# A change to a kernel

A Trainium2 kernel in Tile. Each change is traced through the code before it is run; then its result is given, and at the end why.

## The inputs

The reference program's inputs, by name, type and shape:

~~~text
x: float32 [8, 512, 256]
ctx_1024: float32 [8, 512, 256]
L0_attn_w_qkv: float32 [256, 768]
L0_attn_w_proj: float32 [256, 256]
L0_xattn_Wq: float32 [256, 256]
L0_xattn_bq: float32 [256]
L0_xattn_Wk: float32 [256, 256]
L0_xattn_bk: float32 [256]
L0_xattn_Wv: float32 [256, 256]
L0_xattn_bv: float32 [256]
L0_xattn_Wo: float32 [256, 256]
L0_xattn_bo: float32 [256]
L0_ffn_wqkv: float32 [2, 256, 1536]
L0_ffn_q_scale: float32 [2, 64]
L0_ffn_k_scale: float32 [2, 64]
L0_ffn_wo: float32 [2, 512, 256]
L0_ffn_ln_g: float32 [2, 256]
L0_ffn_ln_b: float32 [2, 256]
L0_ffn_w1: float32 [2, 256, 1364]
L0_ffn_b1: float32 [2, 1364]
L0_ffn_w2: float32 [2, 682, 256]
L0_ffn_b2: float32 [2, 256]
~~~

## The kernel

This version passes the check below. Parts that the changes do not touch are left out, as marked.

~~~python
from contextlib import ExitStack
import concourse.bass as bass
import concourse.tile as tile
from concourse import mybir
from concourse.masks import make_identity
from concourse._compat import with_exitstack
F32 = mybir.dt.float32
F32R = mybir.dt.float32r
AF = mybir.ActivationFunctionType
ALU = mybir.AluOpType
AX = mybir.AxisListType
PSUM = bass.MemoryType.PSUM
DRAM = bass.MemoryType.DRAM
N = 512
D = 256
NW = 4
# ... lines 17 to 19 left out
def tile_decoder(
    ctx: ExitStack,
    tc: tile.TileContext,
    x, xT, ctxT,
# ... lines 24 to 28 left out
):
    nc = tc.nc
    B = x.shape[0]
    const = ctx.enter_context(tc.tile_pool(name="const", bufs=1))
    ident = const.tile([128, 128], F32, name="ident")
    make_identity(nc, ident)
    nhalf = const.tile([128, 16], F32, name="nhalf")
    nc.vector.memset(nhalf, -0.5)
    drp = ctx.enter_context(tc.tile_pool(name="drp", bufs=2, space=DRAM))
    dr1 = ctx.enter_context(tc.tile_pool(name="dr1", bufs=1, space=DRAM))
    NL = f_w1.shape[0]
    xd = [[dr1.tile([N, D], F32, name=f"xd{s}_{b}") for b in range(B)] for s in range(2 * NL + 2)]
    def tok(a):
# ... lines 42 to 47 stand in the diff
                mybir.DependencyInfo(mybir.DependencyClass.NoSync, mybir.DependencyReason.DATA),
                reason="order",
            )
        last[0] = r.ins.name
        return r
    def mm(out_, a, b_, start, stop):
        pin(nc.tensor.matmul(out_, a, b_, start=start, stop=stop))
    def mm3(out_, terms):
        n = len(terms)
        for i, (a, b_) in enumerate(terms):
            mm(out_, a, b_, i == 0, i == n - 1)
    def passes(ah, al, bh, bl):
        return [(ah, bh), (ah, bl), (al, bh)]
    def load_split(wp, stg, name, src, cols):
        h = wp.tile([128, 2, cols], F32R, name=name + "h", tag=name + "h")
        l = wp.tile([128, 2, cols], F32R, name=name + "l", tag=name + "l")
        v = src.rearrange("(c p) m -> p c m", p=128)
        for c in range(2):
            f = stg.tile([128, cols], F32, name="wst", tag="wst")
            nc.sync.dma_start(out=f, in_=v[:, c])
            nc.scalar.copy(h[:, c], f)
            nc.vector.tensor_tensor(l[:, c], f, h[:, c].bitcast(F32), ALU.subtract)
        return h, l
    def transpose_split(psp, tag, src, hi, lo):
        ps = psp.tile([128, 512], F32, name="trp", tag=tag)
        for w in range(NW):
            pin(nc.tensor.transpose(ps[:, w * 128:(w + 1) * 128], src[:, w, :], ident))
        nc.scalar.copy(hi, ps)
        nc.vector.tensor_tensor(lo, ps, hi.bitcast(F32), ALU.subtract)
    def layer_norm(sp, y, o):
        st = sp.tile([128, NW, 6], F32, name="lnst", tag="lnst")
        mv = sp.tile([128, NW, 2], F32, name="lnmv", tag="lnmv")
        for w in range(NW):
            nc.vector.bn_stats(st[:, w], y[:, w])
            nc.vector.bn_aggr(mv[:, w], st[:, w])
        rstd_scale(sp, mv, y, o)
    def rstd_of(sp, mv):
        rs = sp.tile([128, NW], F32, name="lnrs", tag="lnrs")
        nc.gpsimd.tensor_scalar(rs, mv[:, :, 1], EPS, None, ALU.add)
        nc.gpsimd.tensor_tensor(rs, rs, nhalf[:, :NW], ALU.pow)
        return rs
    def rstd_scale(sp, mv, y, o):
        rstd_apply(rstd_of(sp, mv), mv, y, o)
    def rstd_apply(rs, mv, y, o):
        for w in range(NW):
            nc.vector.tensor_scalar(
                o[:, w], y[:, w], mv[:, w, 0:1], rs[:, w:w + 1], ALU.subtract, ALU.mult
            )
    def merge(jobs):
        items = []
        for k, (g, n, t0, t1) in enumerate(jobs):
            for j in range(n):
                items.append((t0 + (t1 - t0) * (j + 0.5) / n, k, j))
        items.sort()
        for _, k, _ in items:
            next(jobs[k][0], None)
        for g, *_ in jobs:
            assert next(g, None) is None and g.gi_frame is None, g
    def attentions():
        with ExitStack() as es:
            wp = es.enter_context(tc.tile_pool(name="aw", bufs=1))
            stk = es.enter_context(tc.tile_pool(name="stk", bufs=1))
            stg = es.enter_context(tc.tile_pool(name="awst", bufs=1))
            p2 = es.enter_context(tc.tile_pool(name="ap2", bufs=2))
            p1 = es.enter_context(tc.tile_pool(name="ap1", bufs=1))
# ... lines 113 to 122 stand in the diff
            nc.vector.memset(zt, 0.0)
            ones = wp.tile([32, N], F32, name="ones")
            nc.vector.memset(ones, 1.0)
            dhs = [[dr1.tile([16, 64, N], F32, name=f"dh{j}_{i}") for i in range(2)]
                   for j in range(2)]
            for j in range(2):
                for d in dhs[j]:
                    nc.sync.dma_start(
                        out=d[:, 48:64].rearrange("h r n -> r h n"),
                        in_=zt[0:16].unsqueeze(1).to_broadcast([16, 16, N]),
                    )
                    if j:
                        nc.sync.dma_start(
                            out=d[:, 62:64].rearrange("h r n -> r h n"),
                            in_=ones[0:2].unsqueeze(1).to_broadcast([2, 16, N]),
# ... lines 138 to 140 left out
            for i in range(NST):
# ... lines 142 to 144 left out
                Qst.append(q)
                Kst.append(k)
            Vst = []
            for i in range(2):
                v = stk.tile([128, NW, 16, 32], F32, name=f"Vst{i}")
                nc.gpsimd.memset(v, 1.0)
                Vst.append(v)
            def load_weights(kind):
# ... lines 153 to 157 left out
                else:
                    h = wp.tile([128, 2, 512], F32R, name="wqkh1", tag="wqkh1")
                    l = wp.tile([128, 2, 512], F32R, name="wqkl1", tag="wqkl1")
                    for j, src in enumerate((c_wq, c_wk)):
                        v = src.rearrange("(c p) m -> p c m", p=128)
# ... lines 163 to 165 left out
                        nc.scalar.copy(hh, f)
                        nc.vector.tensor_tensor(
                            l[:, :, j * 256:(j + 1) * 256], f, hh.bitcast(F32), ALU.subtract
# ... lines 169 to 175 left out
                    bv = wp.tile([128, D], F32, name="bv")
                    nc.sync.dma_start(out=bv, in_=c_bv.to_broadcast([128, D]))
                    W["bv"] = bv
                    bo = wp.tile([128, D], F32, name="bo")
                    nc.sync.dma_start(out=bo, in_=c_bo.to_broadcast([128, D]))
                    W["bo"] = bo
                return W
            def from_dram_T(src, name):
                f = p1.tile([128, 2, N], F32, name="xTf", tag="xTf")
                nc.sync.dma_start(out=f, in_=src.rearrange("(c p) n -> p c n", p=128))
                h = p1.tile([128, 2, N], F32R, name=name + "h", tag=name + "h")
                l = p1.tile([128, 2, N], F32R, name=name + "l", tag=name + "l")
                nc.scalar.copy(h, f)
                nc.gpsimd.tensor_tensor(l, f, h.bitcast(F32), ALU.subtract)
# ... lines 190 to 195 left out
            def load_stage(i):
# ... lines 197 to 199 left out
                S = state(i)
                if kind == 0:
                    S["q"] = S["k"] = from_dram_T(xT[b], "xq")
                else:
                    S["k"] = from_dram_T(ctxT[b], "xk")
                    xr = p1.tile([128, NW, D], F32, name="xr", tag="xr")
                    nc.sync.dma_start(out=xr, in_=tok(xd[0][b]))
                    S["xr"] = xr
                yield
            def res_stage(i):
                S = St[i]
                kind, b = seq[i]
                r = p2.tile([128, NW, D], F32, name="res", tag="res")
                nc.sync.dma_start(out=r, in_=tok(x[b]) if kind == 0 else tok(xd[0][b]))
                S["res"] = r
                yield
                if kind == 1:
                    nc.gpsimd.tensor_tensor(
                        r, r, S["W"]["bo"].unsqueeze(1).to_broadcast([128, NW, D]), ALU.add
                    )
                yield
            def qk_stage(i):
                S = St[i]
                kind, b, W = S["kind"], S["b"], S["W"]
                wh, wl = W["qk"]
                for j in (1, 0):
                    if j == 0 and kind == 1:
                        xh = p1.tile([128, 2, N], F32R, name="xqh", tag="xqh")
                        xl = p1.tile([128, 2, N], F32R, name="xql", tag="xql")
                        for c in range(2):
                            transpose_split(
                                ps_m, "m", S["xr"][:, :, c * 128:(c + 1) * 128],
                                xh[:, c], xl[:, c],
                            )
                            yield
                        S["q"] = (xh, xl)
                    sh, sl = S["k"] if j else S["q"]
                    hi = p2.tile([128, 2, N], F32R, name="phi", tag="phi")
                    lo = p2.tile([128, 2, N], F32R, name="plo", tag="plo")
                    A = p1.tile([128, 2, N], F32, name="A", tag="A")
                    if kind == 0:
                        T2 = p1.tile([128, 2, N], F32, name="T2", tag="T2")
                    for e in range(2):
                        ps = ps_m.tile([128, N], F32, name="pqk", tag="m")
                        sl_ = slice(j * 256 + e * 128, j * 256 + e * 128 + 128)
                        t = []
                        for c in range(2):
                            t += passes(wh[:, c, sl_], wl[:, c, sl_], sh[:, c], sl[:, c])
                        mm3(ps, t)
                        if kind == 0:
                            nc.scalar.copy(A[:, e], ps)
                        else:
                            bb = W["bqk"][:, j * 2 + e:j * 2 + e + 1]
                            nc.scalar.activation(A[:, e], ps, AF.Identity, bias=bb)
                        yield
# ... lines 255 to 273 left out
            def v_stage(i):
                S = St[i]
                W = S["W"]
                kh, kl = S["k"]
                V = S["V"] = Vst[i % 2]
                vh, vl = W["v"]
                for w in range(NW):
                    ps = ps_m.tile([128, D], F32, name="pv", tag="m")
                    ts = slice(w * 128, w * 128 + 128)
# ... lines 283 to 286 left out
                    pv = ps.rearrange("p (h d) -> p h d", d=16)
# ... lines 288 to 309 left out
            def max_stage(k):
                Q, K = Qst[k % NST], Kst[k % NST]
                nm = sp.tile([128, 4, NW], F32, name="nm", tag="nm")
                for hh in range(4):
                    for qc in range(NW):
                        ps = ps_s.tile([128, N], F32, name="pss", tag="s")
# ... lines 316 to 330 left out
                for par in range(2):
                    nc.sync.dma_start(
                        out=Q[par * 64 + 62:par * 64 + 64].rearrange(
                            "p (g two) n -> p two g n", two=2
                        )[:, par].bitcast(F32),
                        in_=md[:, :, par],
                    )
                yield
            pend = []
            def pv_stage(k):
                i, qd = divmod(k, 4)
                S = St[i]
                scale = 0.25 if S["kind"] == 0 else 1.0
                Q, K = Qst[k % NST], Kst[k % NST]
                if qd % 2 == 0:
                    S["od", qd // 2] = drp.tile([2, 128, N], F32, name="od", tag="od")
                S["po", qd] = ps_o.tile([128, N], F32, name="po", tag="o")
                for kc in range(NW):
                    pts = []
                    for hh in range(4):
                        ps = ps_t.tile([128, N], F32, name="pst", tag="t")
                        mm(ps, K[:, hh // 2, kc * 128:kc * 128 + 128], Q[:, hh, :], True, True)
                        pt = ptp.tile([128, N], F32, name="pt", tag="pt")
                        nc.scalar.activation(pt, ps, AF.Exp, scale=scale)
                        pts.append(pt)
                        if hh < 3:
                            yield
                    if pend:
                        pend.pop()()
                    pend.append(lambda kc=kc, pts=pts: pv_mm(S, qd, kc, pts))
                    yield
            def flush():
                pend.pop()()
                yield
            def pv_mm(S, qd, kc, pts):
                po, V = S["po", qd], S["V"]
                for hh in (3, 0, 1, 2):
                    mm(
                        po[hh * 32:hh * 32 + 32, :], V[:, kc, qd * 4 + hh, :], pts[hh],
                        kc == 0, kc == NW - 1,
                    )
                if kc == NW - 1:
                    half = qd // 2
                    ob = p2.tile([128, N], F32, name="ob", tag="ob")
                    nc.scalar.copy(ob, po)
                    od = S["od", half]
                    nc.sync.dma_start(out=od[qd % 2], in_=ob)
                    if qd % 2 == 1:
                        odv = od.rearrange("g (h r) n -> (g h) r n", r=32)
                        sm = sp.tile([128, 32], F32, name="sm", tag="sm")
                        nc.sync.dma_start(
                            out=sm, in_=odv[:, 16].rearrange("h (j n) -> h j n", n=32)
                        )
                        OTr = p2.tile([128, N], F32, name="OTr", tag="OTr")
                        nc.sync.dma_start(out=OTr, in_=odv[:, 0:16])
                        S["nrm", half] = (sm, OTr)
            def norm_a(i, half):
                S = St[i]
                sm, OTr = S["nrm", half]
                rs = sp.tile([128, 32], F32, name="rs", tag="rs")
                nc.vector.reciprocal(rs, sm)
                rd = drp.tile([8, N], F32, name="rd", tag="rd")
                nc.sync.dma_start(out=rd.rearrange("h (j n) -> (h j) n", n=32), in_=rs)
                R = p2.tile([128, N], F32, name="R", tag="R")
                nc.sync.dma_start(out=R, in_=rd.unsqueeze(1).to_broadcast([8, 16, N]))
                S["R", half] = R
                yield
            def norm_b(i, half):
                S = St[i]
                sm, OTr = S["nrm", half]
                nc.gpsimd.tensor_tensor(OTr, OTr, S["R", half], ALU.mult)
                OTh = p1.tile([128, N], F32R, name="OTh", tag=f"OTh{half}")
                OTl = p1.tile([128, N], F32R, name="OTl", tag=f"OTl{half}")
                nc.scalar.copy(OTh, OTr)
                nc.gpsimd.tensor_tensor(OTl, OTr, OTh.bitcast(F32), ALU.subtract)
                S["OT", half] = (OTh, OTl)
                yield
            def end_stage(i):
                S = St[i]
                wh, wl = S["W"]["p"]
                y = S["res"]
                st = sp.tile([128, NW, 6], F32, name="lnst", tag="lnst")
                mv = sp.tile([128, NW, 2], F32, name="lnmv", tag="lnmv")
                for w in range(NW):
                    ps = ps_m.tile([128, D], F32, name="pp", tag="m")
                    ts = slice(w * 128, w * 128 + 128)
                    t = []
                    for half in range(2):
                        oh, ol = S["OT", half]
                        t += passes(oh[:, ts], ol[:, ts], wh[:, half], wl[:, half])
                    mm3(ps, t)
                    nc.vector.tensor_tensor(y[:, w], ps, y[:, w], ALU.add)
                    nc.vector.bn_stats(st[:, w], y[:, w])
                    nc.vector.bn_aggr(mv[:, w], st[:, w])
                    yield
                rs = rstd_of(sp, mv)
                yield
                rstd_apply(rs, mv, y, y)
                nc.sync.dma_start(out=tok(xd[S["kind"]][S["b"]]), in_=y)
                del St[i]
                yield
            seq = []
            for kind in range(2):
                for b in range(B):
                    seq.append((kind, b))
# ... lines 436 to 438 left out
            jobs = []
            for i in range(L):
                k = 4 * i
                jobs += [
# ... lines 443 to 448 left out
                for half in range(2):
                    jobs += [
# ... lines 451 to 453 left out
                for qd in range(4):
                    jobs += [
                        (fill_stage(k + qd), 1, k + qd - 2.6, k + qd - 2.6),
                        (max_stage(k + qd), 17, k + qd - 2.0, k + qd - 1.0),
                        (pv_stage(k + qd), 16, k + qd, k + qd + 1.0),
                    ]
            jobs.append((flush(), 1, 4 * L + 0.1, 4 * L + 0.1))
            merge(jobs)
    attentions()
    def local_attention(l):
        with ExitStack() as es:
            wp = es.enter_context(tc.tile_pool(name="lw", bufs=1))
# ... lines 466 to 473 stand in the diff
            wqh, wql = load_split(wp, stg, "fwqkv", f_wqkv[l], 1536)
            woh = wp.tile([128, 4, D], F32R, name="fwoh")
            wol = wp.tile([128, 4, D], F32R, name="fwol")
            f = stg.tile([128, 4, D], F32, name="wst3", tag="wst")
            nc.sync.dma_start(out=f, in_=f_wo[l].rearrange("(c p) m -> p c m", p=128))
            nc.scalar.copy(woh, f)
            nc.vector.tensor_tensor(wol, f, woh.bitcast(F32), ALU.subtract)
            mask = wp.tile([128, 2, 256], F32, name="mask")
            nc.sync.dma_start(out=mask, in_=t_mask.rearrange("t p n -> p t n"))
            xp = wp.tile([128, 4, NW, 64], F32, name="xp")
            nc.sync.dma_start(out=xp, in_=t_xp.rearrange("t (w p) d -> p t w d", p=128))
            qk = wp.tile([128, 4, 64], F32, name="qk")
            for j, s in enumerate((f_qs[l:l + 1], f_ks[l:l + 1])):
                nc.sync.dma_start(out=qk[:, 2 * j], in_=s.to_broadcast([128, 64]))
                nc.sync.dma_start(
                    out=qk[:, 2 * j + 1, 0:32], in_=s[:, 32:64].to_broadcast([128, 32])
                )
                nc.sync.dma_start(
                    out=qk[:, 2 * j + 1, 32:64], in_=s[:, 0:32].to_broadcast([128, 32])
                )
            for j in range(4):
# ... lines 495 to 630 stand in the diff
            wp = es.enter_context(tc.tile_pool(name="mw", bufs=1))
# ... lines 632 to 637 stand in the diff
            ps_o = es.enter_context(tc.tile_pool(name="mps_o", bufs=2, space=PSUM))
            NC1 = 11 * 128
            w1h = wp.tile([128, 2, NC1], F32R, name="w1h")
            w1l = wp.tile([128, 2, NC1], F32R, name="w1l")
            w1f = stg.tile([128, 2, NC1], F32, name="w1f")
            gb = wp.tile([128, 2, 2], F32, name="gb")
            nc.sync.dma_start(out=gb[:, 0], in_=f_g[l].rearrange("(c p) -> p c", p=128))
            nc.sync.dma_start(out=gb[:, 1], in_=f_b[l].rearrange("(c p) -> p c", p=128))
# ... lines 646 to 657 left out
            b2 = wp.tile([128, D], F32, name="b2")
            nc.sync.dma_start(out=b2, in_=f_b2[l:l + 1].to_broadcast([128, D]))
# ... lines 660 to 666 left out
            pb = ps_m.tile([128, 11], F32, name="pb", tag="m")
            for j in range(11):
                for c in range(2):
                    mm(
# ... lines 671 to 674 left out
            nc.vector.tensor_tensor(b1e, pb, b1, ALU.add)
            for c in range(2):
                nc.vector.tensor_scalar(w1f[:, c], w1f[:, c], gb[:, 0, c:c + 1], None, ALU.mult)
                nc.scalar.copy(w1h[:, c], w1f[:, c])
                nc.vector.tensor_tensor(w1l[:, c], w1f[:, c], w1h[:, c].bitcast(F32), ALU.subtract)
            w2h = wp.tile([128, 6, D], F32R, name="w2h")
            w2l = wp.tile([128, 6, D], F32R, name="w2l")
            w2f = stg.tile([128, 6, D], F32, name="w2f")
            nc.sync.dma_start(
                out=w2f[:, 0:5], in_=f_w2[l, 0:640].rearrange("(c p) m -> p c m", p=128)
            )
            nc.sync.dma_start(out=w2f[0:42, 5], in_=f_w2[l, 640:682])
            for rr, cc in ((slice(0, 128), slice(0, 5)), (slice(0, 42), slice(5, 6))):
                nc.scalar.copy(w2h[rr, cc], w2f[rr, cc])
# ... lines 689 to 698 stand in the diff
                nc.sync.dma_start(
# ... lines 700 to 705 stand in the diff
                for w in range(NW):
# ... lines 707 to 748 stand in the diff
                    )
# ... lines 750 to 776 stand in the diff
def layout(inputs):
    import numpy as np
    f = lambda a: np.ascontiguousarray(np.asarray(a))
    g = {k: np.asarray(v) for k, v in inputs.items()}
    perm = np.arange(256).reshape(16, 8, 2).transpose(2, 0, 1).reshape(-1)
    a = {}
    a["x"] = f(g["x"])
    a["xT"] = f(g["x"].transpose(0, 2, 1))
# ... lines 785 to 813 left out
    for m in (sc, 1.0 / sc):
        tb.append(np.concatenate([c * m, c * m], axis=1))
        tb.append(np.concatenate([-s * m, s * m], axis=1))
# ... lines 817 to 822 left out
_ARGS = ["x", "xT", "ctxT", "s_wqk", "s_wv", "s_wp", "c_wq", "c_wk", "c_wv", "c_wo", "c_bqk",
         "c_bv", "c_bo", "f_wqkv", "f_qs", "f_ks", "f_wo", "f_g", "f_b", "f_w1", "f_b1", "f_w2",
         "f_b2", "t_cs", "t_xp", "t_mask"]
def kernel(**inputs):
    import concourse.bacc as _bacc
    from concourse.bass_utils import run_bass_kernel_spmd as _run
    arrays = layout(inputs)
    nc = _bacc.Bacc("TRN2", target_bir_lowering=False, num_devices=1)
    args = []
    for n in _ARGS:
# ... lines 833 to 839 stand in the diff
~~~

## The check

Each version is built for the chip and then run in the instruction-level simulator with its race detector on. The run must end, and the outputs must be finite and agree with the reference within bounds. A version can fail by a data race, a semaphore race, a deadlock, NaN or inf, wrong values, a read of memory that it has not written, or a refusal by the build. The simulator fills memory that was never written with NaN and refuses most reads of bytes that still belong to an earlier tile. Tile gives a tile its slot at its first write; tiles of one tag take their slots in the order in which the code first writes them, while other ready work may be reordered; a deadlock over slots is found when the kernel is built.

## Change 1, to the kernel above

~~~diff
--- before.py
+++ after.py
@@ -42,6 +42,7 @@
         return a.rearrange("(w p) d -> p w d", p=128)
     last = [None]
     def pin(r):
+        return r
         if last[0] is not None:
             tc.add_manual_dep(
                 r.ins, last[0],
@@ -113,10 +114,10 @@
             ptp = es.enter_context(tc.tile_pool(name="ptp", bufs=8))
             p3 = es.enter_context(tc.tile_pool(name="ap3", bufs=3))
             sp = es.enter_context(tc.tile_pool(name="asm", bufs=3))
-            ps_s = es.enter_context(tc.tile_pool(name="ps_s", bufs=2, space=PSUM))
+            ps_s = es.enter_context(tc.tile_pool(name="ps_s", bufs=3, space=PSUM))
             ps_t = es.enter_context(tc.tile_pool(name="ps_t", bufs=3, space=PSUM))
             ps_o = es.enter_context(tc.tile_pool(name="ps_o", bufs=1, space=PSUM))
-            ps_m = es.enter_context(tc.tile_pool(name="ps_m", bufs=2, space=PSUM))
+            ps_m = es.enter_context(tc.tile_pool(name="ps_m", bufs=1, space=PSUM))
             cs = wp.tile([128, 2, N], F32, name="cs")
             nc.sync.dma_start(out=cs, in_=t_cs.rearrange("t p n -> p t n"))
             zt = wp.tile([32, N], F32, name="zt")
@@ -466,8 +467,11 @@
             stg = es.enter_context(tc.tile_pool(name="lwst", bufs=2))
             p2 = es.enter_context(tc.tile_pool(name="lp2", bufs=2))
             p3 = es.enter_context(tc.tile_pool(name="lp3", bufs=3))
-            sp = es.enter_context(tc.tile_pool(name="lsm", bufs=4))
-            ps_m = es.enter_context(tc.tile_pool(name="lps_m", bufs=3, space=PSUM))
+            p4 = es.enter_context(tc.tile_pool(name="lp4", bufs=4))
+            p6 = es.enter_context(tc.tile_pool(name="lp6", bufs=6))
+            sp = es.enter_context(tc.tile_pool(name="lsm", bufs=8))
+            ps_m = es.enter_context(tc.tile_pool(name="lps_m", bufs=2, space=PSUM))
+            ps_r = es.enter_context(tc.tile_pool(name="lps_r", bufs=1, space=PSUM))
             ps_s = es.enter_context(tc.tile_pool(name="lps_s", bufs=2, space=PSUM))
             ps_t = es.enter_context(tc.tile_pool(name="lps_t", bufs=2, space=PSUM))
             ps_o = es.enter_context(tc.tile_pool(name="lps_o", bufs=1, space=PSUM))
@@ -495,136 +499,195 @@
                 nc.gpsimd.tensor_tensor(
                     xp[:, j], xp[:, j], qk[:, j:j + 1].to_broadcast([128, NW, 64]), ALU.mult
                 )
-            for b in range(B):
-                xs = p2.tile([128, NW, D], F32, name="xs", tag="xs")
+            BS = {}
+            WS = {}
+            def x_stage(b):
+                S = BS[b] = {}
+                xs = p3.tile([128, NW, D], F32, name="xs", tag="xs")
                 nc.sync.dma_start(out=xs, in_=tok(xd[1 + 2 * l][b]))
-                x0h = p2.tile([128, N], F32R, name="x0h", tag="x0h")
-                x0l = p2.tile([128, N], F32R, name="x0l", tag="x0l")
-                x1h = p2.tile([128, N + 1], F32R, name="x1h", tag="x1h")
-                x1l = p2.tile([128, N + 1], F32R, name="x1l", tag="x1l")
-                nc.vector.memset(x1h[:, 0:1].bitcast(F32), 0.0)
-                nc.vector.memset(x1l[:, 0:1].bitcast(F32), 0.0)
-                transpose_split(ps_m, "m", xs[:, :, 0:128], x0h, x0l)
-                transpose_split(ps_m, "m", xs[:, :, 128:256], x1h[:, 1:], x1l[:, 1:])
-                kTh = p2.tile([128, 4, N], F32R, name="kTh", tag="kTh")
-                kTl = p2.tile([128, 4, N], F32R, name="kTl", tag="kTl")
-                V = p2.tile([128, NW, N], F32, name="V", tag="V")
-                for w in range(NW):
-                    ts = slice(w * 128, w * 128 + 128)
-                    qTh = p3.tile([128, 4, 128], F32R, name="qTh", tag="qTh")
-                    qTl = p3.tile([128, 4, 128], F32R, name="qTl", tag="qTl")
-                    for j in range(3):
-                        ps = ps_m.tile([128, N], F32, name="pqkv", tag="m")
-                        js = slice(j * 512, j * 512 + 512)
-                        t = passes(x0h[:, ts], x0l[:, ts], wqh[:, 0, js], wql[:, 0, js])
-                        t += passes(x1h[:, ts], x1l[:, ts], wqh[:, 1, js], wql[:, 1, js])
-                        mm3(ps, t)
-                        if j == 2:
-                            nc.scalar.copy(V[:, w], ps)
-                            continue
-                        sq = p2.tile([128, N], F32, name="sq", tag="sq")
-                        nc.scalar.activation(sq, ps, AF.Square)
-                        ss = sp.tile([128, 8], F32, name="ss", tag="ss")
-                        nc.vector.tensor_reduce(
-                            ss, sq.rearrange("p (h d) -> p h d", d=64), AX.X, ALU.add
-                        )
-                        nc.vector.tensor_scalar(ss, ss, 1e-24, None, ALU.max)
-                        rn = sp.tile([128, 8], F32, name="rn", tag="rn")
-                        nc.gpsimd.tensor_tensor(rn, ss, nhalf[:, :8], ALU.pow)
-                        qn = p2.tile([128, 8, 64], F32, name="qn", tag="qn")
-                        nc.vector.tensor_tensor(
-                            qn, ps.rearrange("p (h d) -> p h d", d=64),
-                            rn.unsqueeze(2).to_broadcast([128, 8, 64]), ALU.mult,
-                        )
-                        T2 = p2.tile([128, 8, 64], F32, name="rT2", tag="rT2")
-                        for a in range(2):
-                            nc.gpsimd.tensor_tensor(
-                                T2[:, :, a * 32:a * 32 + 32],
-                                qn[:, :, 32 - a * 32:64 - a * 32],
-                                xp[:, 2 * j + 1, w:w + 1, a * 32:a * 32 + 32].to_broadcast(
-                                    [128, 8, 32]
-                                ),
-                                ALU.mult,
-                            )
-                        T1 = p2.tile([128, 8, 64], F32, name="rT1", tag="rT1")
+                S["xs"] = xs
+                yield
+                t = [p2.tile([128, N + c], F32R, name=f"x{c}{r}", tag=f"x{c}{r}")
+                     for c in range(2) for r in "hl"]
+                nc.vector.memset(t[2][:, 0:1].bitcast(F32), 0.0)
+                nc.vector.memset(t[3][:, 0:1].bitcast(F32), 0.0)
+                S["xT"] = t
+                for c in range(2):
+                    transpose_split(
+                        ps_m, "m", xs[:, :, c * 128:c * 128 + 128],
+                        t[2 * c][:, c:], t[2 * c + 1][:, c:],
+                    )
+                    yield
+                S["k"] = [p2.tile([128, 4, N], F32R, name=f"kT{r}", tag=f"kT{r}") for r in "hl"]
+                S["V"] = p2.tile([128, NW, N], F32, name="V", tag="V")
+            def qkv_stage(i):
+                b, w = divmod(i, NW)
+                S = BS[b]
+                x0h, x0l, x1h, x1l = S["xT"]
+                ts = slice(w * 128, w * 128 + 128)
+                R = WS[i] = {}
+                for j in range(3):
+                    ps = ps_m.tile([128, N], F32, name="pqkv", tag="m")
+                    js = slice(j * 512, j * 512 + 512)
+                    t = passes(x0h[:, ts], x0l[:, ts], wqh[:, 0, js], wql[:, 0, js])
+                    t += passes(x1h[:, ts], x1l[:, ts], wqh[:, 1, js], wql[:, 1, js])
+                    mm3(ps, t)
+                    if j == 2:
+                        nc.scalar.copy(S["V"][:, w], ps)
+                        yield
+                        continue
+                    sq = p2.tile([128, N], F32, name="sq", tag="sq")
+                    nc.scalar.activation(sq, ps, AF.Square)
+                    ss = sp.tile([128, 8], F32, name="ss", tag="ss")
+                    nc.vector.tensor_reduce(
+                        ss, sq.rearrange("p (h d) -> p h d", d=64), AX.X, ALU.add
+                    )
+                    nc.vector.tensor_scalar(ss, ss, 1e-24, None, ALU.max)
+                    rn = sp.tile([128, 8], F32, name="rn", tag="rn")
+                    nc.gpsimd.tensor_tensor(rn, ss, nhalf[:, :8], ALU.pow)
+                    qn = p2.tile([128, 8, 64], F32, name="qn", tag="qn")
+                    nc.vector.tensor_tensor(
+                        qn, ps.rearrange("p (h d) -> p h d", d=64),
+                        rn.unsqueeze(2).to_broadcast([128, 8, 64]), ALU.mult,
+                    )
+                    T2 = p2.tile([128, 8, 64], F32, name="rT2", tag="rT2")
+                    for a in range(2):
                         nc.gpsimd.tensor_tensor(
-                            T1, qn, xp[:, 2 * j, w:w + 1].to_broadcast([128, 8, 64]), ALU.mult
-                        )
-                        nc.gpsimd.tensor_tensor(T1, T1, T2, ALU.add)
-                        pt = ps_t.tile([128, 4, 128], F32, name="ptr", tag="t")
-                        for g in range(4):
-                            nc.tensor.transpose(
-                                pt[:, g], T1[:, 2 * g:2 * g + 2].rearrange("p h d -> p (h d)"), ident
-                            )
-                        hi = qTh if j == 0 else kTh[:, :, ts]
-                        lo = qTl if j == 0 else kTl[:, :, ts]
-                        nc.scalar.copy(hi, pt)
-                        nc.vector.tensor_tensor(lo, pt, hi.bitcast(F32), ALU.subtract)
-                    nk = 128 if w == 0 else 256
-                    k0 = 0 if w == 0 else (w - 1) * 128
-                    ks = slice(k0, k0 + nk)
-                    P = p2.tile([128, 8, 256], F32, name="P", tag="P")
-                    sm = sp.tile([128, 8], F32, name="lsum", tag="lsum")
-                    for h0 in (0, 1, 4, 5):
-                        r = slice(h0 % 2 * 64, h0 % 2 * 64 + 64)
-                        heads = (h0, h0 + 2)
-                        ps = ps_s.tile([128, 2, 256], F32, name="pls", tag="s")
-                        for i, h in enumerate(heads):
-                            g = h // 2
-                            t = passes(qTh[r, g], qTl[r, g], kTh[r, g, ks], kTl[r, g, ks])
-                            mm3(ps[:, i, :nk], t)
-                        ms = p3.tile([128, 2, 256], F32, name="ms", tag="ms")
-                        n8 = sp.tile([128, 2], F32, name="n8", tag="n8")
-                        for i, h in enumerate(heads):
-                            nc.vector.tensor_tensor_reduce(
-                                ms[:, i, :nk], ps[:, i, :nk],
-                                mask[:, 0, 128:256] if w == 0 else mask[:, 0, :],
-                                1.0, -3.0e38, ALU.add, ALU.max, n8[:, i:i + 1],
-                            )
-                        nc.vector.tensor_scalar(n8, n8, -8.0, None, ALU.mult)
-                        for i, h in enumerate(heads):
-                            nc.scalar.activation(
-                                P[:, h, :nk], ms[:, i, :nk], AF.Exp,
-                                bias=n8[:, i:i + 1], scale=8.0, accum_out=sm[:, h:h + 1],
-                            )
-                    rs = sp.tile([128, 8], F32, name="lrs", tag="lrs")
+                            T2[:, :, a * 32:a * 32 + 32],
+                            qn[:, :, 32 - a * 32:64 - a * 32],
+                            xp[:, 2 * j + 1, w:w + 1, a * 32:a * 32 + 32].to_broadcast(
+                                [128, 8, 32]
+                            ),
+                            ALU.mult,
+                        )
+                    T1 = p4.tile([128, 8, 64], F32, name="rT1", tag="rT1")
+                    nc.gpsimd.tensor_tensor(
+                        T1, qn, xp[:, 2 * j, w:w + 1].to_broadcast([128, 8, 64]), ALU.mult
+                    )
+                    nc.gpsimd.tensor_tensor(T1, T1, T2, ALU.add)
+                    R["r", j] = T1
+                    yield
+            def rot_stage(i):
+                b, w = divmod(i, NW)
+                R = WS[i]
+                kTh, kTl = BS[b]["k"]
+                ts = slice(w * 128, w * 128 + 128)
+                R["q"] = [p3.tile([128, 4, 128], F32R, name=f"qT{r}", tag=f"qT{r}") for r in "hl"]
+                for j in (1, 0):
+                    T1 = R["r", j]
+                    pt = ps_r.tile([128, 4, 128], F32, name="ptr", tag="r")
+                    for g in range(4):
+                        nc.tensor.transpose(
+                            pt[:, g], T1[:, 2 * g:2 * g + 2].rearrange("p h d -> p (h d)"), ident
+                        )
+                    hi, lo = R["q"] if j == 0 else (kTh[:, :, ts], kTl[:, :, ts])
+                    nc.scalar.copy(hi, pt)
+                    nc.vector.tensor_tensor(lo, pt, hi.bitcast(F32), ALU.subtract)
+                    yield
+            def score_stage(i):
+                b, w = divmod(i, NW)
+                R = WS[i]
+                kTh, kTl = BS[b]["k"]
+                qTh, qTl = R["q"]
+                nk = 128 if w == 0 else 256
+                k0 = 0 if w == 0 else (w - 1) * 128
+                ks = slice(k0, k0 + nk)
+                R["P"] = {}
+                for h0 in (0, 1, 4, 5):
+                    r = slice(h0 % 2 * 64, h0 % 2 * 64 + 64)
+                    ps = ps_s.tile([128, 2, 256], F32, name="pls", tag="s")
+                    for n, h in enumerate((h0, h0 + 2)):
+                        g = h // 2
+                        mm3(ps[:, n, :nk],
+                            passes(qTh[r, g], qTl[r, g], kTh[r, g, ks], kTl[r, g, ks]))
+                    ms = p3.tile([128, 2, 256], F32, name="ms", tag="ms")
+                    n8 = sp.tile([128, 2], F32, name="n8", tag="n8")
+                    for n in range(2):
+                        nc.vector.tensor_tensor_reduce(
+                            ms[:, n, :nk], ps[:, n, :nk],
+                            mask[:, 0, 128:256] if w == 0 else mask[:, 0, :],
+                            1.0, -3.0e38, ALU.add, ALU.max, n8[:, n:n + 1],
+                        )
+                    nc.vector.tensor_scalar(n8, n8, -8.0, None, ALU.mult)
+                    P = p6.tile([128, 2, 256], F32, name="P", tag="P")
+                    sm = sp.tile([128, 2], F32, name="lsum", tag="lsum")
+                    for n in range(2):
+                        nc.scalar.activation(
+                            P[:, n, :nk], ms[:, n, :nk], AF.Exp,
+                            bias=n8[:, n:n + 1], scale=8.0, accum_out=sm[:, n:n + 1],
+                        )
+                    rs = sp.tile([128, 2], F32, name="lrs", tag="lrs")
                     nc.vector.reciprocal(rs, sm)
                     nc.gpsimd.tensor_tensor(
                         P[:, :, :nk], P[:, :, :nk],
-                        rs.unsqueeze(2).to_broadcast([128, 8, nk]), ALU.mult,
-                    )
-                    nch = nk // 128
-                    PT = p2.tile([128, 8, 2, 128], F32, name="PT", tag="PT")
-                    for g in range(4):
-                        pt = ps_t.tile([128, 2, 2, 128], F32, name="ptp", tag="t")
+                        rs.unsqueeze(2).to_broadcast([128, 2, nk]), ALU.mult,
+                    )
+                    R["P"][h0], R["P"][h0 + 2] = P[:, 0], P[:, 1]
+                    yield
+            def out_stage(i):
+                b, w = divmod(i, NW)
+                R = WS[i]
+                S = BS[b]
+                V = S["V"]
+                nch = 1 if w == 0 else 2
+                po = ps_o.tile([128, 4, 128], F32, name="plo", tag="o")
+                def pv(g, PT):
+                    for c in range(nch):
+                        kw = w if w == 0 else w - 1 + c
                         for par in range(2):
-                            for c in range(nch):
-                                nc.tensor.transpose(
-                                    pt[:, par, c], P[:, 2 * g + par, c * 128:c * 128 + 128], ident
-                                )
-                        eng = nc.scalar.copy if g % 2 == 0 else nc.vector.tensor_copy
-                        eng(PT[:, 2 * g:2 * g + 2, :nch], pt[:, :, :nch])
-                    po = ps_o.tile([128, 4, 128], F32, name="plo", tag="o")
-                    for g in range(4):
+                            h = 2 * g + par
+                            mm(
+                                po[par * 64:par * 64 + 64, g], V[:, kw, h * 64:h * 64 + 64],
+                                PT[:, par, c], c == 0, c == nch - 1,
+                            )
+                prev = None
+                for g in range(4):
+                    pt = ps_t.tile([128, 2, 2, 128], F32, name="ptp", tag="t")
+                    for par in range(2):
                         for c in range(nch):
-                            kw = w if w == 0 else w - 1 + c
-                            for par in range(2):
-                                h = 2 * g + par
-                                nc.tensor.matmul(
-                                    po[par * 64:par * 64 + 64, g], V[:, kw, h * 64:h * 64 + 64],
-                                    PT[:, h, c], start=(c == 0), stop=(c == nch - 1),
-                                )
-                    OTh = p2.tile([128, 4, 128], F32R, name="LOTh", tag="LOTh")
-                    OTl = p2.tile([128, 4, 128], F32R, name="LOTl", tag="LOTl")
-                    nc.scalar.copy(OTh, po)
-                    nc.vector.tensor_tensor(OTl, po, OTh.bitcast(F32), ALU.subtract)
-                    py = ps_m.tile([128, D], F32, name="py", tag="m")
-                    t = []
-                    for c in range(4):
-                        t += passes(OTh[:, c], OTl[:, c], woh[:, c], wol[:, c])
-                    mm3(py, t)
-                    nc.vector.tensor_tensor(xs[:, w], py, xs[:, w], ALU.add)
-                nc.sync.dma_start(out=tok(xd[2 + 2 * l][b]), in_=xs)
+                            nc.tensor.transpose(
+                                pt[:, par, c], R["P"][2 * g + par][:, c * 128:c * 128 + 128], ident
+                            )
+                    PT = p4.tile([128, 2, 2, 128], F32, name="PT", tag="PT")
+                    eng = nc.scalar.copy if g % 2 == 0 else nc.vector.tensor_copy
+                    eng(PT[:, :, :nch], pt[:, :, :nch])
+                    if prev:
+                        pv(*prev)
+                    prev = (g, PT)
+                    yield
+                pv(*prev)
+                OTh = p2.tile([128, 4, 128], F32R, name="LOTh", tag="LOTh")
+                OTl = p2.tile([128, 4, 128], F32R, name="LOTl", tag="LOTl")
+                nc.scalar.copy(OTh, po)
+                nc.vector.tensor_tensor(OTl, po, OTh.bitcast(F32), ALU.subtract)
+                R["O"] = (OTh, OTl)
+                yield
+            def wo_stage(i):
+                b, w = divmod(i, NW)
+                OTh, OTl = WS[i]["O"]
+                xs = BS[b]["xs"]
+                py = ps_m.tile([128, D], F32, name="py", tag="m")
+                t = []
+                for c in range(4):
+                    t += passes(OTh[:, c], OTl[:, c], woh[:, c], wol[:, c])
+                mm3(py, t)
+                nc.vector.tensor_tensor(xs[:, w], py, xs[:, w], ALU.add)
+                del WS[i]
+                if w == NW - 1:
+                    nc.sync.dma_start(out=tok(xd[2 + 2 * l][b]), in_=xs)
+                yield
+            jobs = []
+            for b in range(B):
+                jobs.append((x_stage(b), 4, 4 * b - 5.0, 4 * b - 3.0))
+            for i in range(NW * B):
+                jobs += [
+                    (qkv_stage(i), 3, i - 3.0, i - 2.0),
+                    (rot_stage(i), 2, i - 1.8, i - 1.3),
+                    (score_stage(i), 4, i - 1.0, i),
+                    (out_stage(i), 5, i + 0.2, i + 1.2),
+                    (wo_stage(i), 1, i + 1.5, i + 1.5),
+                ]
+            merge(jobs)
     def feed_forward(l):
         last = l == f_w1.shape[0] - 1
         with ExitStack() as es:
@@ -632,6 +695,7 @@
             stg = es.enter_context(tc.tile_pool(name="mwst", bufs=1))
             p2 = es.enter_context(tc.tile_pool(name="mp2", bufs=2))
             up = es.enter_context(tc.tile_pool(name="mup", bufs=2))
+            p3 = es.enter_context(tc.tile_pool(name="mp3", bufs=3))
             sp = es.enter_context(tc.tile_pool(name="msm", bufs=4))
             ps_m = es.enter_context(tc.tile_pool(name="mps_m", bufs=2, space=PSUM))
             ps_g = es.enter_context(tc.tile_pool(name="mps_g", bufs=4, space=PSUM))
@@ -689,10 +753,12 @@
                 nc.vector.tensor_tensor(
                     w2l[rr, cc], w2f[rr, cc], w2h[rr, cc].bitcast(F32), ALU.subtract
                 )
-            for b in range(B):
+            BS = {}
+            def h_stage(b):
+                S = BS[b] = {}
+                src = xd[2 + 2 * l][b]
                 hs = p2.tile([128, NW, 128], F32, name="hs", tag="hs")
                 nc.vector.memset(hs[0:1, 0], 0.0)
-                src = xd[2 + 2 * l][b]
                 xs = p2.tile([128, NW, D], F32, name="xs", tag="xs")
                 nc.sync.dma_start(out=xs, in_=tok(src))
                 nc.sync.dma_start(out=hs[1:128, 0], in_=src[0:127, 128:256])
@@ -700,6 +766,7 @@
                     out=hs[:, 1:4],
                     in_=src[127:511, 128:256].rearrange("(w p) d -> p w d", p=128),
                 )
+                yield
                 hn = p2.tile([128, 2, NW, 128], F32, name="hn", tag="hn")
                 st = sp.tile([128, NW, 2, 6], F32, name="hst", tag="hst")
                 mv = sp.tile([128, NW, 2], F32, name="hmv", tag="hmv")
@@ -707,42 +774,54 @@
                     nc.vector.bn_stats(st[:, w, 0], xs[:, w, 0:128])
                     nc.vector.bn_stats(st[:, w, 1], hs[:, w])
                     nc.vector.bn_aggr(mv[:, w], st[:, w])
+                    yield
                 rs = rstd_of(sp, mv)
+                yield
                 for w in range(NW):
-                    for c, src in enumerate((xs[:, w, 0:128], hs[:, w])):
+                    for c, a in enumerate((xs[:, w, 0:128], hs[:, w])):
                         nc.vector.tensor_scalar(
-                            hn[:, c, w], src, mv[:, w, 0:1], rs[:, w:w + 1],
+                            hn[:, c, w], a, mv[:, w, 0:1], rs[:, w:w + 1],
                             ALU.subtract, ALU.mult,
                         )
-                hTh = p2.tile([128, 2, N], F32R, name="hTh", tag="hTh")
-                hTl = p2.tile([128, 2, N], F32R, name="hTl", tag="hTl")
-                for c in range(2):
-                    transpose_split(ps_m, "m", hn[:, c], hTh[:, c], hTl[:, c])
+                    yield
                 xb = p2.tile([128, NW, D], F32, name="xb", tag="xb")
+                S["xb"] = xb
                 nc.gpsimd.tensor_tensor(
                     xb, xs, b2.unsqueeze(1).to_broadcast([128, NW, D]), ALU.add
                 )
-                U = []
-                def w1_terms(j, m):
+                if last:
+                    x0 = p2.tile([128, NW, D], F32, name="x0", tag="x0")
+                    nc.sync.dma_start(out=x0, in_=tok(xd[1][b]))
+                    nc.gpsimd.tensor_tensor(xb, xb, x0, ALU.add)
+                yield
+                S["h"] = [p2.tile([128, 2, N], F32R, name=f"hT{r}", tag=f"hT{r}") for r in "hl"]
+                for c in range(2):
+                    transpose_split(ps_m, "m", hn[:, c], S["h"][0][:, c], S["h"][1][:, c])
+                    yield
+            def w1_stage(b):
+                S = BS[b]
+                hTh, hTl = S["h"]
+                U = S["U"] = []
+                def w1_terms(j):
                     t = []
                     for c in range(2):
-                        s = slice(j * 128, j * 128 + m)
+                        s = slice(j * 128, j * 128 + 128)
                         t += passes(w1h[:, c, s], w1l[:, c, s], hTh[:, c], hTl[:, c])
                     return t
                 for c in range(6):
                     rows = 128 if c < 5 else 42
                     if c < 5:
+                        pg = ps_g.tile([128, N], F32, name="pg", tag="g")
+                        mm3(pg, w1_terms(5 + c))
                         pa = ps_g.tile([128, N], F32, name="pa", tag="g")
-                        mm3(pa, w1_terms(c, 128))
-                        pg = ps_g.tile([128, N], F32, name="pg", tag="g")
-                        mm3(pg, w1_terms(5 + c, 128))
+                        mm3(pa, w1_terms(c))
                         gin, gbias, abias = pg, b1e[:, 5 + c:6 + c], b1e[:, c:c + 1]
                     else:
                         pa = ps_g.tile([128, N], F32, name="pat", tag="g")
-                        mm3(pa, w1_terms(10, 128))
+                        mm3(pa, w1_terms(10))
                         gin, gbias = pa[64:106], b1e[64:106, 10:11]
                         abias = b1e[0:42, 10:11]
-                    gg = p2.tile([128, N], F32, name="gg", tag="gg")
+                    gg = p3.tile([128, N], F32, name="gg", tag="gg")
                     nc.scalar.activation(gg[:rows], gin, AF.Gelu, bias=gbias)
                     nc.vector.scalar_tensor_tensor(
                         gg[:rows], pa[:rows], abias, gg[:rows], ALU.add, ALU.mult
@@ -750,27 +829,47 @@
                     uh = up.tile([128, N], F32R, name="uh", tag=f"uh{c}")
                     ul = up.tile([128, N], F32R, name="ul", tag=f"ul{c}")
                     nc.scalar.copy(uh[:rows], gg[:rows])
-                    nc.vector.tensor_tensor(
+                    nc.gpsimd.tensor_tensor(
                         ul[:rows], gg[:rows], uh[:rows].bitcast(F32), ALU.subtract
                     )
                     U.append((uh, ul, rows))
+                    yield
+            def w2_stage(b):
+                S = BS[b]
+                xb = S["xb"]
                 if last:
-                    x0 = p2.tile([128, NW, D], F32, name="x0", tag="x0")
-                    nc.sync.dma_start(out=x0, in_=tok(xd[1][b]))
-                    nc.gpsimd.tensor_tensor(xb, xb, x0, ALU.add)
+                    st = sp.tile([128, NW, 6], F32, name="lnst", tag="lnst")
+                    mv = sp.tile([128, NW, 2], F32, name="lnmv", tag="lnmv")
                 for w in range(NW):
                     ts = slice(w * 128, w * 128 + 128)
                     po = ps_o.tile([128, D], F32, name="po2", tag="o")
                     t = []
-                    for c, (uh, ul, rows) in enumerate(U):
+                    for c, (uh, ul, rows) in enumerate(S["U"]):
                         t += passes(uh[:rows, ts], ul[:rows, ts], w2h[:rows, c], w2l[:rows, c])
                     mm3(po, t)
                     nc.vector.tensor_tensor(xb[:, w], po, xb[:, w], ALU.add)
+                    if last:
+                        nc.vector.bn_stats(st[:, w], xb[:, w])
+                        nc.vector.bn_aggr(mv[:, w], st[:, w])
+                    yield
                 if last:
-                    layer_norm(sp, xb, xb)
+                    rs = rstd_of(sp, mv)
+                    yield
+                    rstd_apply(rs, mv, xb, xb)
                     nc.sync.dma_start(out=tok(out[b]), in_=xb)
                 else:
+                    yield
                     nc.sync.dma_start(out=tok(xd[3 + 2 * l][b]), in_=xb)
+                del BS[b]
+                yield
+            jobs = []
+            for b in range(B):
+                jobs += [
+                    (h_stage(b), 13, b - 2.6, b - 1.1),
+                    (w1_stage(b), 6, b - 1.0, b),
+                    (w2_stage(b), 6, b + 0.1, b + 1.2),
+                ]
+            merge(jobs)
     for l in range(NL):
         local_attention(l)
         feed_forward(l)
@@ -833,7 +932,7 @@
         a = arrays[n]
         args.append(nc.dram_tensor(n, a.shape, mybir.dt.from_np(a.dtype), kind="ExternalInput").ap())
     o = nc.dram_tensor("out", arrays["x"].shape, F32, kind="ExternalOutput").ap()
-    with tile.TileContext(nc) as tc:
+    with tile.TileContext(nc, schedule_with_timeline_sim=True) as tc:
         tile_decoder(tc, *args, o)
     r = _run(nc, [arrays], core_ids=[0])
     return r.results[0]["out"]
~~~

### Trace

1. The hunks, in order.
- `pin` returns at once: the NoSync order edges between TensorE instructions go, in all stages.
- `attentions`: `ps_s` 2→3 slots, `ps_m` 2→1.
- `local_attention` pools: new `p4`, `p6`, `ps_r`; `sp` 4→8; `ps_m` 3→2.
- Local body becomes generators, interleaved by `merge`. `xs` goes to `p3`, `rT1` and `PT` to `p4`, `P` to `p6` as [128,2,256].
- `feed_forward`: new `p3` for `gg`; three generators; `ul` moves to GpSimd; `x0` add moves earlier; layer norm inlined.
- `TileContext` gains `schedule_with_timeline_sim=True`.

2. Do the PSUM banks fit? Attention: 3+3+1+1 = 8. Local: m 2, r 1, s 2, t 2, o 1 = 8, each tile 512 fp32 at most. Feed-forward stays 2+4+2 = 8.

3. Do the yield counts satisfy `merge`? It calls `next` n times, then once more expecting the end, so yields ≤ n. `x_stage` 3 of 4 (the fourth call runs the `S["k"]`, `S["V"]` tail), qkv 3/3, rot 2/2, score 4/4, out 5/5, wo 1/1. `h_stage` 1+4+1+4+1+2 = 13, `w1_stage` 6, `w2_stage` 4+1+1 = 6 on both branches. The assert holds.

4. Is each dictionary entry set before use? Step times are t0+(t1−t0)(j+0.5)/n.
- x(b): 4b−4.75, −4.25, −3.75, −3.25. qkv(4b) starts at 4b−2.83, after the tail.
- qkv(i): i−2.83, −2.5, −2.17. rot(i): i−1.675, −1.425. score(i): i−0.875, −0.625, −0.375, −0.125. out(i): i+0.3 … i+1.1. wo(i): i+1.5.
- score(i) reads kT windows w−1 and w, written by rot(i−1), rot(i). out(i) reads V windows w−1, w from qkv. All earlier.
- `R["P"]`: h0 = 0,1,4,5 sets heads 0,2 / 1,3 / 4,6 / 5,7; all eight exist before i+0.3.
- Feed-forward: h(b) ends near b−1.16, w1(b) runs b−0.92 to b−0.08, w2(b) from b+0.19.

5. Local SBUF slots: is a slot needed while its holder still has a reader traced later?
- `xs` (3): xs(b) last read at 4b+4.5; xs(b+3) written at 4b+7.25.
- `x0h…x1l` (2): last read by qkv(4b+3) at 4b+0.83; set b+2 written at 4b+3.75.
- `kT` (2): last read 4b+2.875; b+2 first written 4b+6.3. `V` (2): last read 4b+4.1; b+2 written 4b+5.83.
- `rT1` (4): pair i is read by i−1.425; pair i+2 written from i−0.83.
- `qT` (3): read until i−0.125; i+3 written at i+1.575.
- `LOT` (2): read i+1.5; i+2 written i+3.1. `PT` (4): at most two live.
None collides.

6. `P` has 6 slots and four tiles per window. Name them A(h0=0), B(1), C(4), D(5). In out(i), g=0 (i+0.3) reads heads 0,1 = A,B; g=1 (i+0.5) heads 2,3 = A,B; g=2 (i+0.7) and g=3 (i+0.9) read C,D. So A,B free after i+0.5 and C,D after i+0.9.
Window i+1 writes A' at i+0.125 (5 live), B' at i+0.375 (6 live), C' at i+0.625 (A,B freed: C,D,A',B',C' = 5), D' at i+0.875 (6). The peak is exactly 6, and each write follows the last reader of a freed slot. Window 0 starts with 4; the last window has no successor.

7. Local PSUM slots. `po` has 1 slot: po(i) is first written by `pv(*prev)` at g=1 (i+0.5) and last read by the `OTl` subtract at i+1.1; po(i+1) is first written at i+1.5. `ptr`, `pls`, `ptp`, `pqkv`, `py`, `trp` are each written and fully read inside one step, so later tiles wait only on earlier-traced readers.

8. Feed-forward slots. `hs`, `hn`, `xs` of b are last read by b−1.16; the b+2 loads come at b−0.54. `xb` (2): xb(b) is stored at about b+1.11; xb(b+2) is written at step j=10, b−0.6+1.5·10.5/13 = b+0.61. That is a third live `xb`, so the question is whether this deadlocks.

9. Following it. At time b+0.61 these are live: xb(b) (written b−1.39, last read b+1.11), xb(b+1) (written b−0.39, last read b+2.11). xb(b+2) needs a third slot of a 2-slot tag and must wait for the store of xb(b). Tile assigns slots at first write and may reorder other ready work, so a wait alone is no deadlock; a cycle is needed.
- The release of xb(b) needs w2(b) steps at b+0.19, .38, .56, .74, .93, 1.11. Those traced after b+0.61 are w=3, `rstd_of`, and the store.
- w=3 needs `po2` (predecessors all in w2) and U(b), complete at b−0.08. Neither depends on xb(b+2).
- With `last`: `rstd_of` writes tag `lnrs` at b+0.93. The earlier `lnrs` write is h(b+2)'s at j=5 (b+0.03), which precedes xb(b+2) and does not read it; 4 slots, short lives. `lnst`, `lnmv` belong to w2 alone.
- `x0`(b+2) loads at b+0.61 and holds a slot until the delayed add; nothing in w2(b) writes `x0`.
- The delayed GpSimd add is placed after the release in the scheduled order, with no manual edge pinning it. No cycle forms; the cost is a stall.
- `hT` (2): hT(b) last read b−0.08; hT(b+2) written b+0.73. `uh{c}`/`ul{c}` (2): U(b) last read b+0.74; U(b+2) from b+1.08.

10. What goes with `pin`? Accumulation groups could now interleave on TensorE, and the Trainium skill, PSUM — Partial Sum Buffer, states that a start flag clears the written-bits of the whole bank over the quadrants written.
- One group per tile (`pqk`, `pp`, `py`, `po2`, `pg`) is safe: live tiles have separate banks, and one group's matmuls write the same bytes, a write-after-write dependence.
- Attention `po[hh*32:hh*32+32]`: one quadrant per group.
- Local `po`: par 0 and 1 take partitions 0–63 and 64–127. Groups g share quadrants in disjoint columns, traced one `pv` at a time. These matmuls were unpinned before, so only the bank-level tracking of one tile keeps g+1's start behind g's second chunk.
- `pls`: groups n=0,1 share a bank and quadrants and were pinned. All six matmuls read the `qT`, `kT` tiles and write one tile under the same tracking. Both use row range `r`, one row tile per PSUM tile.
- `pb`: eleven column groups, same argument; its operands are left out.

11. Attention `ps_m` with 1 slot. `trp`, `pqk`, `pp` are fully read before their `yield`. The readers of `pv` in `v_stage` are in lines left out. Without the pin chain a late reader would only delay the next `m` write unless it needed that write.

12. Operands and values. The GpSimd `ul` subtract reads SBUF `gg[:rows]`, `uh[:rows]`, both written for those rows. At w=0, `P[:, n, :128]` is written and only c=0 read; `PT[:, :, :nch]` matches. `t[2][:, c:]` is 512 wide after the zeroed column. `xb = xs + b2 + x0`, then `+ po`, is the same sum as before.

13. SBUF growth, local, per partition: `xs` +4 KiB, `rT1` +4, `P` 16→12, `PT` 16→8: net −4 KiB. Feed-forward: `gg` +2 KiB, `sp` tags unchanged. On the new `TileContext` keyword the Trainium skill does not say.

14. Weighing. No fault is certain. The riskiest new access is the third `xb` write at b+0.61, closed because the store `dma_start(out=tok(...), in_=xb)` of batch b depends on nothing that waits for xb(b+2). Next come unpinned groups sharing `pls`, which would give wrong values on the chip if interleaved, then the single attention `ps_m` slot. The forecast is a pass, with deadlock and wrong values as the remaining risks.

Verdict before the run: it passes the check (chance of passing: 66 in 100).

### Result

The version passed the check.

## Why change 1 passed

A near version deadlocked:

~~~text
DeadlockException: Deadlock detected!
Tile xs_13508 (needed by I-13509, InstDMACopy from kernel.py::507) is waiting for a slot of tag 'xs' (without tag= or offset=, a tile's tag is its name) of pool 'lp2' (bufs=2); all of that tag's slots are held by xs_12562, xs_12748.
Tile x1h_14470 (needed by I-14472, InstMemset from kernel.py::512) is waiting for a slot of tag 'x1h' (without tag= or offset=, a tile's tag is its name) of pool 'lp2' (bufs=2); all of that tag's slots are held by x1h_12828, x1h_13632.
[cut]
~~~

From that version to this one:

~~~diff
--- before.py
+++ after.py
@@ -504,5 +504,5 @@
             def x_stage(b):
                 S = BS[b] = {}
-                xs = p2.tile([128, NW, D], F32, name="xs", tag="xs")
+                xs = p3.tile([128, NW, D], F32, name="xs", tag="xs")
                 nc.sync.dma_start(out=xs, in_=tok(xd[1 + 2 * l][b]))
                 S["xs"] = xs
~~~

The easiest break is the slot count of `xs` in the interleaved local stage, and `xs = p3.tile(...)` keeps it right. By the job times, xs(b) is loaded at 4b−4.75 and last read by the store in `wo_stage(4b+3)` at 4b+4.5. xs(b+2) is loaded at 4b+3.25, so three are live. With three slots the next, xs(b+3), comes at 4b+7.25, after xs(b) is free.

The near version has `p2`, and its message shows that: `xs_13508`, a DMA copy, waits for tag 'xs' in 'lp2' (bufs=2), held by `xs_12562` and `xs_12748`. The likely cycle, which the cut message does not spell out: x(b+2) writes `trp` at 4b+3.75 and 4b+4.25, and its transposes read xs(b+2). `py` of `wo_stage(4b+3)` shares tag "m", is traced at 4b+4.5, and the store that frees xs(b) needs it. The `x1h` wait is likely a consequence.

The rule comes from the check's statement: a slot is given at first write, and tiles of one tag are first written in code order. The deadlock was found at build, so no program reached a chip. The earlier kernel had `xs` in `p2` safely because its batch loop ended with the store before the next batch began.

The trace in hindsight. The forecast was right. Step 5 decided it: xs(b) is last read at 4b+4.5 and xs(b+3) is written at 4b+7.25. It never tested two slots and did not name the tag "m" cycle; step 14 ranked `xb` riskier.

Step 5 holds: V "last read 4b+4.1" is right, and kT "b+2 first written 4b+6.3" is 4b+6.325 rounded. Step 13 is incomplete, not false: "`sp` tags unchanged" is said of feed-forward and holds, but the local sum leaves out `sp` going from 4 to 8 slots.

The pass settles the third `xb` (step 9) and the new keyword. The unpinned `pls` and `pb` order (step 10) held in the simulator only; chip not run. Step 10 credits bank-level tracking with ordering the groups in local `po`, `pls` and `pb`: Tile does not order two TensorE accesses to one PSUM bank beyond queue order, and queue order is what step 10 needs. Steps 10 and 11 also rested on left-out lines.

To carry over. When a batch loop becomes interleaved stages, count each long-lived tile's overlap in the merged order. Where it exceeds `bufs`, check whether the holder's release needs a later tile of a tag that the waiting tile's readers write first.
